# A change to a kernel

A Trainium2 kernel in raw Bass. Each change is traced through the code before it is run; then its result is given, and at the end why.

## The inputs

From the reference program:

~~~python
kernel_name = 'mk_hybrid_d1_jaxref_r8_484a71'
~~~

The reference program's inputs, by name, type and shape:

~~~text
L0_attn_a_x: float32 [4, 256, 512]
L0_attn_a_w_attn: float32 [1536, 512]
L0_attn_a_w_proj: float32 [512, 512]
L0_attn_a_adapter_wte: float32 [10, 512]
L0_attn_a_gating: float32 [1]
L0_attn_b_in_proj_w: float32 [18560, 512]
L0_attn_b_conv_w: float32 [10240, 1, 4]
L0_attn_b_conv_b: float32 [10240]
L0_attn_b_dt_bias: float32 [128]
L0_attn_b_A_log: float32 [128]
L0_attn_b_D: float32 [128]
L0_attn_b_norm_w: float32 [8192]
L0_attn_b_out_w: float32 [512, 8192]
L0_ffn_weight: float32 [512, 512]
L0_ffn_bias: float32 [512]
L0_ffn_centroids: float32 [64, 512]
L0_ffn_assignments: int32 [512]
~~~

## The kernel

This version passes the check below. Parts that the changes do not touch are left out, as marked.

~~~python
from contextlib import ExitStack
import numpy as np
import concourse.bass as bass
from concourse import mybir
F32 = mybir.dt.float32
F32R = mybir.dt.float32r
BF16 = mybir.dt.bfloat16
I32 = mybir.dt.int32
ALU = mybir.AluOpType
ACT = mybir.ActivationFunctionType
AX = mybir.AxisListType
P = 128
B, T, C = 4, 256, 512
ROWS = B * T
NT = ROWS // P
KT = C // P
EPS = 1e-5
MASKED = -1e30
HEADS, HD = 32, 16
SLOT = 32
HG = HEADS // 4
# ... lines 22 to 26 left out
MH, MP, MN, MG, MK = 128, 64, 128, 8, 4
PAIRS = MH // 2 // MG
NXT = MH * MP // P
GHEADS = MH // MG
BLK = 3 * P
GS = MH * MP // MG
def at_least(engine, semaphore, value):
    if isinstance(value, int) and value <= 0:
        return
    engine.wait_ge(semaphore, value)
def layernorm_stats(nc, dve, x, t, stats, mv, s, base):
    dve.bn_stats(stats[:, t, :], x[:, t, :]).then_inc(s["stat"], 1)
    dve.wait_ge(s["stat"], 2 * (base + t) + 1)
    dve.bn_aggr(mv[:, t, :], stats[:, t, :]).then_inc(s["stat"], 1)
def layernorm_rstd(pool, t, mv, mhalf, s, base):
    pool.wait_ge(s["stat"], 2 * (base + t + 1))
    pool.tensor_scalar(mv[:, t, 1:2], mv[:, t, 1:2], EPS, None, ALU.add).then_inc(s["veps"], 1)
    pool.wait_ge(s["veps"], base + t + 1)
    pool.tensor_tensor(mv[:, t, 1:2], mv[:, t, 1:2], mhalf[:, 0:1], ALU.pow).then_inc(s["rstd"], 1)
    pool.wait_ge(s["rstd"], base + t + 1)
    pool.tensor_scalar(mv[:, t, 0:1], mv[:, t, 0:1], mv[:, t, 1:2], -1.0, ALU.mult, ALU.mult).then_inc(s["shift"], 1)
class Shared:
    pass
def build_layernorm(nc, sh, ctx, tag, bank0, full, into=None):
# ... lines 51 to 54 left out
    ln.mv = ctx.enter_context(nc.sbuf_tensor(tag + "_mv", [P, NT, 2], F32))
    ln.xn = ctx.enter_context(nc.sbuf_tensor(tag + "_xn", [P, 2, C], F32))
# ... lines 57 to 64 left out
    def normalize_act(act, t):
        act.wait_ge(ln.s["shift"], t + 1)
        at_least(act, ln.s["turned"], t - 1)
        act.activation(ln.xn[:, t % 2, :], sh.x[:, t, :], ACT.Identity, scale=ln.mv[:, t, 1:2],
                       bias=ln.mv[:, t, 0:1]).then_inc(ln.s["xn"], 1)
    def turn_pe(pe, t):
        pe.wait_ge(ln.s["xn"], t + 1)
        at_least(pe, ln.s["lo"], t - 1)
# ... lines 73 to 95 left out
        last = pe.matmul(out, ll, rh, start=False, stop=(k == tiles - 1))
    return last
def setup(nc, sh, block, x_in):
# ... lines 99 to 104 left out
    def _(pool):
# ... lines 106 to 109 left out
        pool.affine_select(out=sh.ident[:, :], in_=sh.ident[:, :], compare_op=ALU.not_equal, fill=1.0,
                           base=0, pattern=[[-1, P]], channel_multiplier=1).then_inc(made, 1)
        pool.affine_select(out=sh.mask_qk[:, :], in_=sh.zeros[:, :], compare_op=ALU.is_ge, fill=MASKED,
                           base=0, pattern=[[-1, P]], channel_multiplier=1).then_inc(made, 1)
        pool.affine_select(out=sh.mask_kq[:, :], in_=sh.zeros[:, :], compare_op=ALU.is_ge, fill=MASKED,
                           base=0, pattern=[[1, P]], channel_multiplier=-1).then_inc(made, 1)
# ... lines 116 to 118 left out
def build_attention(nc, sh, ins):
    with ExitStack() as ctx:
        def sb(name, shape, dt=F32):
            return ctx.enter_context(nc.sbuf_tensor("att_" + name, shape, dt))
        sem = lambda name: sh.sem("att_" + name)
        ps, x = sh.ps, sh.x
        q_rows = sb("q_rows", [P, NT, HEADS, SLOT])
        kT = sb("kT", [P, HG, ROWS])
# ... lines 127 to 134 left out
        with inner:
# ... lines 136 to 156 left out
            def _(sp):
                for n, (c, k) in enumerate(chunks):
                    at_least(sp, w_lo_done, n - NRAW + 1)
# ... lines 160 to 186 left out
            def _(act):
# ... lines 188 to 213 left out
                for t in range(NT):
                    if t + 1 < NT:
                        at_least(act, proj, 3 * t)
# ... lines 217 to 235 left out
            def _(dve):
                def rope(t, which, out):
# ... lines 238 to 240 left out
                    co = cos[:, t % 2, :].unsqueeze(1).broadcast_to([P, HEADS, HD])
                    sn = sin[:, t % 2, :].unsqueeze(1).broadcast_to([P, HEADS, HD])
                    dve.wait_ge(proj, 3 * t + which + 1)
                    sc = 0.25 if which == 0 else 1.0
                    dve.scalar_tensor_tensor(out=rot[:, which, :, 0:HD // 2], in0=src[:, :, HD // 2:HD], scalar=-sc,
                                             in1=sn[:, :, 0:HD // 2], op0=ALU.mult, op1=ALU.mult)
                    dve.scalar_tensor_tensor(out=rot[:, which, :, HD // 2:HD], in0=src[:, :, 0:HD // 2], scalar=sc,
                                             in1=sn[:, :, HD // 2:HD], op0=ALU.mult, op1=ALU.mult)
                    dve.scalar_tensor_tensor(out=out, in0=src, scalar=sc, in1=co, op0=ALU.mult, op1=ALU.mult)\
# ... lines 250 to 262 left out
                for t in range(NT):
# ... lines 264 to 273 left out
                    at_least(dve, k_turned, 2 * (t - 1))
                    rope(t, 1, k_rows[:, t % 2, :, 0:HD])
            @block.tensor
            def _(pe):
# ... lines 278 to 293 left out
                def turn_k(t):
                    pe.wait_ge(rope2, 2 * t + 2)
                    for half in range(2):
                        at_least(pe, k_out, 2 * (t - 1) + half + 1)
# ... lines 298 to 323 left out
        units = [(b, hg, half) for b in range(B) for hg in range(HG) for half in range(HALVES)]
# ... lines 325 to 333 left out
        with ExitStack() as inner:
            q_round = inner.enter_context(nc.sbuf_tensor("att_q_round", [P, 2, HG, T], F32R))
            k_round = inner.enter_context(nc.sbuf_tensor("att_k_round", [P, 2, HG, T], F32R))
# ... lines 337 to 340 left out
            def _(act):
                for n in range(4 * B):
                    b = n // 4
                    if n % 4 == 0:
                        at_least(act, scored, HG * HALVES * (b - 1))
                    if n % 4 == 2:
                        act.copy(k_round[:, b % 2, :, :], kT[:, :, b * T:(b + 1) * T]).then_inc(k_rounded, 1)
# ... lines 348 to 351 left out
            def _(dve):
                for u, (b, hg, half) in enumerate(units):
                    dve.wait_ge(scored, u + 1)
                    k0, h0 = 2 * (u % 3), 4 * hg + 2 * half
                    for qt, cols in ((0, slice(0, P)), (1, slice(P, BLK))):
# ... lines 357 to 360 left out
            def _(pe):
                def turn_batch(b):
                    for n in range(4 * b, 4 * b + 4):
                        at_least(pe, q_out, n - 1)
                        turn_q(pe, n // 2, n % 2, ps[:, 6 + n % 2, :]).then_inc(q_turned, 1)
                turn_batch(0)
                for u, (b, hg, half) in enumerate(units):
# ... lines 368 to 370 left out
                    at_least(pe, maxed, u - 2)
                    for s in (2 * half, 2 * half + 1):
                        out, r = ps[:, 2 * (u % 3) + s % 2, :], slice(32 * s, 32 * s + 32)
                        pe.matmul(out[:, 0:P], q_round[r, b % 2, hg, 0:P], k_round[r, b % 2, hg, 0:P],
                                  start=True, stop=False, skip_group_check=True)
                        pe.matmul(out[:, P:BLK], q_round[r, b % 2, hg, P:T], k_round[r, b % 2, hg, :],
                                  start=False, stop=False, skip_group_check=True)
                    for s in (2 * half, 2 * half + 1):
                        last = pe.matmul(diagonals(ps[:, 2 * (u % 3) + s % 2, :]), sh.ident16[:, :],
                                         sh.mask_qk[:, :].unsqueeze(1).broadcast_to([P, 2, P]),
                                         start=False, stop=True, skip_group_check=True)
                    last.then_inc(scored, 1)
                    if hg == HG // 2 and half == 0 and b + 1 < B:
                        turn_batch(b + 1)
        qT = sb("qT", [P, 2, HG, T])
        probs = sb("probs", [P, 2, 4, BLK])
        yT = sb("yT", [P, 2, HG, T])
# ... lines 388 to 399 left out
        scored2, exped, pv, pv_out = sem("scored2"), sem("exped"), sem("pv"), sem("pv_out")
        aux, aux_free = sem("aux_filled"), sem("aux_free")
# ... lines 402 to 404 left out
        NI = B * HG
# ... lines 406 to 408 left out
        for b in range(B):
            t0, t1, i = 2 * b, 2 * b + 1, b * HG
            put(i, ("a_scores", t0))
            put(i + 1, ("a_turn", t0), ("a_scores", t1))
            put(i + 2, ("a_values", t0), ("a_turn", t1))
            put(i + 3, ("a_values", t1))
            put(i + HG + 1, ("y_turn", t0))
            put(i + HG + 2, ("y_turn", t1), ("y_turn2", t0))
            put(i + HG + 3, ("y_turn2", t1), ("project", t0))
            put(i + HG + 4, ("project", t1))
            if b + 1 < B:
                put(i + 5, ("q_turn", t0 + 2))
# ... lines 421 to 432 left out
        def _(sp):
            for k in range(KT):
                at_least(sp, wp_lo, k - 1)
# ... lines 436 to 445 left out
        def _(act):
            for i in range(n_steps):
                if i < NI:
                    act.wait_ge(scored2, i + 1)
                    at_least(act, pv, i - 1)
                    act.activation(probs[:, i % 2, :, :], ps[:, 0:4, 0:BLK], ACT.Exp).then_inc(exped, 1)
                for stage, t in side.get(i, []):
                    if stage == "a_scores":
                        act.wait_ge(aux_free, first_use[(stage, t)] + 1)
                        act.activation(ea[:, t % 2, :, :], ea[:, t % 2, :, :], ACT.Exp,
                                       scale=4.0 / float(np.sqrt(np.float32(C)))).then_inc(a_exp, 1)
        @block.vector
        def _(dve):
            def bank(n):
                return ps[:, 6 + n % 2, :]
            def run(stage, t):
                n = first_use[(stage, t)]
                dve.wait_ge(aux, n + uses[stage])
                if stage == "q_turn":
                    for half in range(2):
                        dve.tensor_copy(qT[:, (t // 2) % 2, 4 * half:4 * half + 4, (t % 2) * P:(t % 2 + 1) * P],
                                        heads_of_bank(bank(n + half))).then_inc(aux_free, 1)
                elif stage == "a_scores":
# ... lines 469 to 471 left out
                    dve.tensor_tensor(ea[:, t % 2, :, :], sc,
                                      am[:, t % 2, :].unsqueeze(2).broadcast_to([P, HEADS, NPRE]),
                                      ALU.subtract).then_inc(aux_free, 1)
                elif stage == "a_turn":
                    dve.tensor_copy(eaT[:, t % 2, :, :], bank(n)[0:8 * NPRE, :].rearrange("p (g c) -> p g c", g=PG))\
                       .then_inc(aux_free, 1)
# ... lines 478 to 481 left out
                    dve.tensor_scalar(asum[:, t % 2, :], asum[:, t % 2, :], gate[:, 0:1], None, ALU.mult)\
                       .then_inc(a_sum, 1)
                elif stage == "a_values":
                    dve.wait_ge(a_sum, 3 * t + 3)
                    dve.tensor_tensor(ya[:, t % 3, :, :], bank(n).rearrange("p (h d) -> p h d", d=HD),
                                      asum[:, t % 2, :].unsqueeze(2).broadcast_to([P, HEADS, HD]),
                                      ALU.mult).then_inc(aux_free, 1)
                elif stage == "y_turn":
                    half_of = [bank(n + half).rearrange("p (h c) -> p h c", c=SLOT) for half in range(2)]
                    hs = [slice(16 * half, 16 * half + 16) for half in range(2)]
                    for half in range(2):
                        dve.reciprocal(rsum[:, t % 2, hs[half]].unsqueeze(2), half_of[half][:, :, HD:HD + 1])\
                           .then_inc(y_inv, 1)
                    dve.wait_ge(y_inv, 2 * t + 2)
                    for half in range(2):
                        dve.tensor_tensor(y[:, t % 2, hs[half], :], half_of[half][:, :, 0:HD],
                                          rsum[:, t % 2, hs[half]].unsqueeze(2).broadcast_to([P, 16, HD]),
                                          ALU.mult).then_inc(aux_free, 1)
                    dve.wait_ge(aux_free, n + 2)
                    dve.tensor_tensor(y[:, t % 2, :, :], y[:, t % 2, :, :], ya[:, t % 3, :, :], ALU.add)\
                       .then_inc(y_ready, 1)
                elif stage == "y_turn2":
# ... lines 504 to 506 left out
                    dve.tensor_tensor(y_lo[:, t % 2, :, :], src, y_hi[:, t % 2, :, :].bitcast(F32), ALU.subtract)\
                       .then_inc(aux_free, 1)
                elif stage == "project":
                    dve.tensor_tensor(x[:, t, :], x[:, t, :], bank(n), ALU.add).then_inc(aux_free, 1)
            run("q_turn", 0)
            run("q_turn", 1)
            for i in range(n_steps):
# ... lines 514 to 516 left out
                if 1 <= i <= NI:
                    dve.wait_ge(pv, i)
                    dve.tensor_copy(yT[:, ((i - 1) // HG) % 2, (i - 1) % HG, :], ps[:, 4 + (i - 1) % 2, 0:T])\
# ... lines 520 to 523 left out
        def _(pe):
            def scores(i):
                b, hg = i // HG, i % HG
                if hg == 0:
                    pe.wait_ge(aux_free, first_use[("q_turn", 2 * b + 1)] + 2)
                at_least(pe, exped, i)
                for s in range(4):
                    out, r = ps[:, s, :], slice(32 * s, 32 * s + 32)
                    pe.matmul(out[:, 0:T], kT[r, hg, b * T:b * T + P], qT[r, b % 2, hg, :],
                              start=True, stop=False, skip_group_check=True)
                    pe.matmul(out[:, T:BLK], kT[r, hg, b * T + P:(b + 1) * T], qT[r, b % 2, hg, P:T],
                              start=False, stop=False, skip_group_check=True)
                for s in range(4):
                    last = pe.matmul(diagonals(ps[:, s, :]), sh.ident16[:, :],
                                     sh.mask_kq[:, :].unsqueeze(1).broadcast_to([P, 2, P]),
                                     start=False, stop=True, skip_group_check=True)
                last.then_inc(scored2, 1)
            def values(i):
                b, hg = i // HG, i % HG
                pe.wait_ge(exped, i + 1)
                at_least(pe, pv_out, i - 1)
                for s in range(4):
                    out, h = ps[32 * s:32 * s + 32, 4 + i % 2, 0:T], 4 * hg + s
                    pe.matmul(out, v[:, 2 * b, h, :], probs[:, i % 2, s, 0:T], start=True, stop=False)
                    last = pe.matmul(out[:, P:T], v[:, 2 * b + 1, h, :], probs[:, i % 2, s, T:BLK],
                                     start=False, stop=True)
                last.then_inc(pv, 1)
            def run(stage, t):
# ... lines 552 to 555 left out
                elif stage == "a_values":
                    pe.wait_ge(aux_free, first_use[("a_turn", t)] + 1)
# ... lines 558 to 561 left out
                elif stage == "project":
                    pe.wait_ge(wp_lo, KT)
                    pe.wait_ge(aux_free, first_use[("y_turn2", t)] + 1)
                for part in range(uses[stage]):
                    at_least(pe, aux_free, n + part - 1)
# ... lines 567 to 605 left out
def build_ffn(nc, sh, ins, tag, out=None):
    with ExitStack() as ctx:
        def sb(name, shape, dt=F32):
            return ctx.enter_context(nc.sbuf_tensor(f"{tag}_{name}", shape, dt))
        sem = lambda name: sh.sem(f"{tag}_{name}")
# ... lines 611 to 616 left out
        bias = sb("bias", [P, C])
# ... lines 618 to 620 left out
        logits_T = sb("logits_T", [NCL, ROWS])
        prob = sb("prob", [P, NT, NCL])
        row = sb("row", [P, 4, NT])
# ... lines 624 to 637 left out
        def _(sp):
# ... lines 639 to 642 left out
            sp.dma_start(bias[:, :], ins["ffn_bias"].partition_broadcast(P)).then_inc(misc, 16)
# ... lines 644 to 649 left out
        def _(pool):
            pool.memset(c_raw[:, :, :], 0.0).then_inc(made, 1)
            pool.iota(cluster_id[:, :], pattern=[[0, 1]], base=0, channel_multiplier=1,
# ... lines 653 to 668 left out
        def _(act):
# ... lines 670 to 684 left out
            act.activation(prob[:, :, :], prob[:, :, :], ACT.Exp, scale=1.0 / TEMPERATURE).then_inc(ex, 1)
            act.wait_ge(masked, 2)
            for t in range(NT):
                at_least(act, summed, t - 1)
                act.activation(bias_hit[:, t % 2, :], bias_m[:, :], ACT.Identity, scale=row[:, 3, t:t + 1])\
                    .then_inc(bias_hit_ready, 1)
        @block.vector
        def _(dve):
# ... lines 693 to 705 left out
            def wide(a):
                return a.unsqueeze(2).broadcast_to([P, NT, NCL])
            dve.wait_ge(turned, 1)
            dve.tensor_reduce(row[:, 0, :], lg, AX.X, ALU.max).then_inc(sm, 1)
            dve.wait_ge(sm, 1)
            dve.tensor_tensor(prob[:, :, :], lg, wide(row[:, 0, :]), ALU.subtract).then_inc(sm, 1)
            dve.wait_ge(ex, 1)
            dve.tensor_reduce(row[:, 1, :], prob[:, :, :], AX.X, ALU.add).then_inc(sm, 1)
            dve.wait_ge(sm, 3)
            dve.reciprocal(row[:, 2, :], row[:, 1, :]).then_inc(sm, 1)
            dve.wait_ge(sm, 4)
            dve.tensor_tensor(prob[:, :, :], prob[:, :, :], wide(row[:, 2, :]), ALU.mult).then_inc(sm, 1)
            dve.wait_ge(sm, 5)
            dve.tensor_reduce(best[:, :], prob[:, :, :].rearrange("p t c -> p c t"), AX.X, ALU.max).then_inc(sm, 1)
            dve.tensor_reduce(row[:, 0, :], prob[:, :, :], AX.X, ALU.max).then_inc(sm, 1)
            dve.wait_ge(sm, 7)
            dve.tensor_scalar(row[:, 3, :], row[:, 0, :], THRESHOLD, None, ALU.is_gt).then_inc(sm, 1)
# ... lines 723 to 730 left out
            dve.tensor_tensor(bias_m[:, :], mask[:, :], bias[:, :], ALU.mult).then_inc(masked, 1)
            dve.wait_ge(masked, 2)
            for t in range(NT):
                hit = row[:, 3, t:t + 1]
                dve.wait_ge(dense, t + 1)
                dve.scalar_tensor_tensor(out=part[:, t % 2, :], in0=ps[:, BANKS[t % 5], :], scalar=hit,
                                         in1=mask[:, :], op0=ALU.mult, op1=ALU.mult).then_inc(dense_read, 1)
# ... lines 738 to 741 left out
        def _(pe):
# ... lines 743 to 749 left out
            def dense_rows(t):
# ... lines 751 to 754 left out
                at_least(pe, dense_read, t - 4)
# ... lines 756 to 783 left out
AUX = ([("out", 0, i) for i in range(2)] + [("cb", b) for b in range(B)] + [("out", 0, i) for i in (2, 3)]
# ... lines 785 to 797 left out
def build_mixer(nc, sh, ins):
    with ExitStack() as ctx:
        def sb(name, shape, dt=F32):
            return ctx.enter_context(nc.sbuf_tensor("mix_" + name, shape, dt))
        sem = lambda name: sh.sem("mix_" + name)
        ps, x = sh.ps, sh.x
        w_stream, wo_stream = ins["w_in_stream"], ins["w_out_T"]
        cum_rows = nc.dram_tensor("cum_rows", (MH, ROWS), F32, kind="Internal").ap()
        xnT_hi = sb("xnT_hi", [P, KT, ROWS], F32R)
        xnT_lo = sb("xnT_lo", [P, KT, ROWS], F32R)
# ... lines 808 to 825 left out
        with ExitStack() as inner:
# ... lines 827 to 830 left out
            head = isb("head", [MH, 3])
            z, e, s1, w2, pl = (isb(n, [MH, ROWS]) for n in ("z", "e", "s1", "w2", "poly"))
            dt, da, cum, ones = (isb(n, [MH, ROWS]) for n in ("dt", "da", "cum", "ones"))
# ... lines 834 to 839 left out
            def _(sp):
                sp.dma_start(wd_raw[:, :, :].rearrange("p k c -> p (k c)"), w_stream[0, :, :]).then_inc(w_in, 16)
                sp.dma_start(head[:, 0:1], ins["dt_bias"].unsqueeze(1)).then_inc(c_in, 16)
                sp.dma_start(head[:, 1:2], ins["A_log"].unsqueeze(1)).then_inc(c_in, 16)
# ... lines 844 to 850 left out
                sp.dma_start(cum_rows, cum[:, :]).then_inc(moved, 16)
# ... lines 852 to 865 left out
            def _(act):
# ... lines 867 to 875 left out
                act.activation(head[:, 2:3], head[:, 1:2], ACT.Exp).then_inc(ex, 1)
                for half in range(2):
                    cols = slice(half * 512, (half + 1) * 512)
                    act.wait_ge(proj, half + 1)
                    act.activation(e[:, cols], ps[:, half, :], ACT.Abs, bias=head[:, 0:1]).then_inc(ex, 1)
                    act.activation(z[:, cols], ps[:, half, :], ACT.Relu, bias=head[:, 0:1]).then_inc(ex, 1)
                act.wait_ge(ex, 5)
                act.activation(e[:, :], e[:, :], ACT.Exp, scale=-1.0).then_inc(ex, 1)
            @block.vector
            def _(dve):
# ... lines 886 to 899 left out
                chained(dve.tensor_tensor(s1[:, :], s1[:, :], e[:, :], ALU.mult))
                chained(dve.tensor_tensor(w2[:, :], s1[:, :], s1[:, :], ALU.mult))
                chained(dve.tensor_scalar(pl[:, :], w2[:, :], 1.0 / 13.0, None, ALU.mult))
                for n in (11, 9, 7, 5, 3):
                    chained(dve.scalar_tensor_tensor(out=pl[:, :], in0=pl[:, :], scalar=1.0 / n, in1=w2[:, :],
                                                     op0=ALU.add, op1=ALU.mult))
                chained(dve.scalar_tensor_tensor(out=pl[:, :], in0=pl[:, :], scalar=1.0, in1=s1[:, :], op0=ALU.add,
                                                 op1=ALU.mult))
                chained(dve.scalar_tensor_tensor(out=dt[:, :], in0=pl[:, :], scalar=2.0, in1=z[:, :], op0=ALU.mult,
                                                 op1=ALU.add))
                chained(dve.tensor_scalar(da[:, :], dt[:, :], head[:, 2:3], -1.0, ALU.mult, ALU.mult))
                dve.wait_ge(made, 1)
                for b in range(B):
                    tb = slice(b * T, (b + 1) * T)
                    chained(dve.tensor_tensor_scan(cum[:, tb], ones[:, tb], da[:, tb], 0.0, ALU.mult, ALU.add))
                for n in range(4):
                    dve.wait_ge(turned, n + 1)
                    dst, scale = ((dt_rows, 1.0), (ncum_rows, -1.0))[n // 2]
                    dve.tensor_scalar(dst[:, 4 * (n % 2):4 * (n % 2) + 4, :],
                                      ps[:, 4 + n, :].rearrange("p (t h) -> p t h", h=MH), scale, None, ALU.mult)
# ... lines 920 to 940 left out
                    for j in range(4):
                        t = 4 * (n % 2) + j
                        last = pe.transpose(ps[:, 4 + n, j * P:(j + 1) * P], src[:, t * P:(t + 1) * P],
                                            sh.ident[:, :])
                    last.then_inc(turned, 1)
        wo_raw = sb("wo_raw", [P, 2, C])
        wo_hi, wo_lo = sb("wo_hi", [P, 4, C], F32R), sb("wo_lo", [P, 4, C], F32R)
# ... lines 948 to 953 stand in the diff
        decay = sb("decay", [P, 2, B, BLK])
        xT = sb("xT", [P, 2, ROWS])
        x_dt = sb("x_dt", [P, NT, P])
        gated = sb("gated", [P, 2, ROWS])
        g_hi, g_lo = sb("g_hi", [P, 4, ROWS], F32R), sb("g_lo", [P, 4, ROWS], F32R)
        square = sb("square", [P, ROWS])
        squares = sb("squares", [P, ROWS])
        ones1 = sb("ones1", [P, 1])
        table = sb("table", [P, 1])
        rstd = sb("rstd", [P, NT])
        u = sb("u", [P, NT, C])
# ... lines 965 to 974 stand in the diff
        rstd_done = sem("rstd_done")
        block = ctx.enter_context(nc.Block())
        def n_product(g, item):
            return LEAD + len(NEXT) * g + NEXT.index(item)
        def n_conv(g, item):
            return LEAD - 2 + len(CONVS) * g + CONVS.index(item)
        def n_gate(g, k):
# ... lines 982 to 992 left out
            return n_aux(g, ("out", k0 - 1, 3)) + 1 if k0 else n_aux(g, AUX[0]) - 2
        def aux_bank(at):
            return ps[:, 6 + at % 2, :]
        def aux_of(use):
            return aux_bank(AUX.index(use))
        def over_groups(engine, body):
            body(0, True, False)
# ... lines 1000 to 1007 stand in the diff
        @block.sync
        def _(sp):
            def load_w(n, at):
                at_least(sp, w_lo_done, n - RAW)
                sp.dma_start(w_raw[:, at % RAW, :], w_stream[bass.ds(n, 1), :, :]).then_inc(w_arrived[at % RAW], 16)
            def load_wo(g, k):
                at_least(sp, wo_lo_done, PAIRS * g + k - 1)
                sp.dma_start(wo_raw[:, k % 2, :], wo_stream[bass.ds(PAIRS * g + k, 1), :, :])\
                    .then_inc(wo_arrived[k % 2], 16)
            def load_spread(g, k, a):
                head = GHEADS * g + 2 * k + a
                at_least(sp, exped, head - 1)
                sp.dma_start(spread[:, a, :], cum_rows[bass.ds(head, 1), :].broadcast_to([P, ROWS]))\
# ... lines 1021 to 1026 stand in the diff
                for k in range(PAIRS):
                    more = not (last and k == PAIRS - 1)
                    mine = w[2 * k:2 * k + 2]
# ... lines 1030 to 1039 stand in the diff
                    load_w(LEAD + len(NEXT) * (g + dg) + j, LEAD + j)
            for n in range(RAW + 1, LEAD + 2):
                load_w(n, n)
            over_groups(sp, body)
        @block.gpsimd
        def _(pool):
            def split_w(n, at, uses):
                if not (isinstance(n, int) and n < 3):
# ... lines 1048 to 1050 left out
                one = ones1[:, 0:1].unsqueeze(2).broadcast_to([P, KT, P])
                pool.tensor_tensor(w_hi[:, at % 2, :, :], raw, one, ALU.mult).then_inc(w_hi_done, 1)
# ... lines 1053 to 1063 left out
            def gate_pair(g, k):
                pair = PAIRS * g + k
                for half in range(2):
# ... lines 1067 to 1069 left out
                    pool.tensor_tensor(gated[:, k % 2, cols], xT[:, k % 2, cols], gated[:, k % 2, cols], ALU.mult)\
# ... lines 1071 to 1073 left out
                    pool.wait_ge(g_hi_done, 2 * pair + half + 1)
                    pool.tensor_tensor(g_lo[:, k % 4, cols], gated[:, k % 2, cols],
                                       g_hi[:, k % 4, cols].bitcast(F32), ALU.subtract).then_inc(g_lo_done, 1)
            def add_square(g, k):
                if k:
                    pool.wait_ge(squared, PAIRS * g + k + 1)
                    pool.tensor_tensor(squares[:, :], squares[:, :], square[:, :], ALU.add).then_inc(summed, 1)
            def group_rstd(g, at):
                pool.wait_ge(aux_free, at)
                pool.tensor_tensor(rstd[:, :], rstd[:, :], sh.mhalf[:, 0:1].broadcast_to([P, NT]), ALU.pow)\
                    .then_inc(rstd_done, 1)
            def body(g, first, last):
                w = ahead(last)
                for k in range(PAIRS):
                    mine = w[2 * k:2 * k + 2]
                    for dg, j in mine[:1]:
                        split_ahead(g, dg, j)
                    if k:
                        add_square(g, k - 1)
                    elif not first:
                        add_square(g - 1, PAIRS - 1)
                    if k == 1 and not first:
                        group_rstd(g - 1, n_aux(g, ("var", 1)) + 1)
                    wo_low(g, k)
                    for dg, j in mine[1:]:
                        split_ahead(g, dg, j)
                    gate_pair(g, k)
# ... lines 1101 to 1106 stand in the diff
            over_groups(pool, body)
            add_square(MG - 1, PAIRS - 1)
            group_rstd(MG - 1, TAIL + 4 + 2)
        @block.scalar
        def _(act):
            def tap0(n_prod, dst, w, bias, half, bank=0):
                act.wait_ge(projected, 2 * (n_prod - 1) + half + 1)
                act.activation(dst[:, half * 512:(half + 1) * 512], ps[:, bank + half, :], ACT.Identity,
                               scale=w, bias=bias).then_inc(tapped, 1)
            def silu_conv(n_cv, dst):
                act.wait_ge(convolved, 6 * (n_cv + 1))
                act.activation(dst, dst, ACT.Silu).then_inc(silu_x, 1)
            def silu_gate(n_prod, dst):
                for half in range(2):
                    act.wait_ge(projected, 2 * (n_prod - 1) + half + 1)
                    act.activation(dst[:, half * 512:(half + 1) * 512], ps[:, half, :], ACT.Silu).then_inc(silu_g, 1)
            def cur_conv(item):
                c = CONVS.index(item)
                return cur[:, c * MK + MK - 1:c * MK + MK], cur[:, len(CONVS) * MK + c:len(CONVS) * MK + c + 1]
# ... lines 1126 to 1138 stand in the diff
                n = PAIRS * g + k + 1
                if not (first and k < 4):
                    act.wait_ge(aux, slots_free(g, k))
                act.wait_ge(wo_arrived[k % 2], 16 * (PAIRS // 2 * g + k // 2 + 1))
                raw = wo_raw[:, k % 2, :]
                act.activation(raw, raw, ACT.Identity, scale=cur_norm[:, k:k + 1]).then_inc(wo_scaled, 1)
                act.wait_ge(wo_scaled, n)
                act.activation(wo_hi[:, k % 4, :], raw, ACT.Identity).then_inc(wo_hi_done, 1)
# ... lines 1147 to 1153 left out
            def square_pair(g, k, first):
# ... lines 1155 to 1159 left out
                else:
                    at_least(act, summed, (PAIRS - 1) * g + k - 1)
                    act.activation(square[:, :], gated[:, k % 2, :], ACT.Square).then_inc(squared, 1)
            def load_exp():
                act.activation(table[:, :], ones1[:, :], ACT.Exp)
            def body(g, first, last):
                act.wait_ge(cur_ready, g + 1)
                for k in range(PAIRS):
                    has_next = not (last and k == PAIRS - 1)
                    buf = (k + 1) % 2
                    if has_next:
                        w, bias = cur_conv(("x", k + 1))
                        tap = lambda half: tap0(n_product(g, ("x", k + 1)), xT[:, buf, :], w, bias, half)
# ... lines 1173 to 1185 left out
                    exps(g, k, 1, range(B))
# ... lines 1187 to 1195 left out
                if not last:
                    for kind, dst in (("b", bT), ("c", cT)):
                        w, bias = cur_conv((kind, 0))
                        for half in range(2):
                            tap0(n_product(g, (kind, 0)), dst, w, bias, half)
                    for kind, dst in (("b", bT), ("c", cT)):
                        silu_conv(n_conv(g, (kind, 0)), dst[:, :])
                    load_exp()
            act.wait_ge(ones_made, 1)
            for n, dst in ((1, bT), (2, cT), (3, xT[:, 0, :])):
# ... lines 1206 to 1208 left out
            for n, dst in ((1, bT[:, :]), (2, cT[:, :]), (3, xT[:, 0, :])):
# ... lines 1210 to 1214 left out
        def _(dve):
            def conv_taps(n_cv, dst, w, half, bank=0):
                dve.wait_ge(tapped, 2 * n_cv + half + 1)
                d = dst[:, half * 512:(half + 1) * 512].rearrange("p (b t) -> p b t", t=T)
                src = ps[:, bank + half, :].rearrange("p (b t) -> p b t", t=T)
                for shift in range(1, MK):
# ... lines 1221 to 1223 left out
                    dve.scalar_tensor_tensor(out=d[:, :, shift:T], in0=src[:, :, 0:T - shift],
                                             scalar=w[:, MK - 1 - shift:MK - shift], in1=d[:, :, shift:T],
                                             op0=ALU.mult, op1=ALU.add).then_inc(convolved, 1)
            def scale_x(before, first_head):
                for half in range(2):
                    dve.wait_ge(aux, before + half + 1)
                    dtb = dt_rows[:, 4 * half:4 * half + 4, bass.ds(first_head, 2)]
                    dve.tensor_tensor(x_dt[:, 4 * half:4 * half + 4, :].rearrange("p t (h c) -> p t h c", c=MP),
                                      aux_bank(half).rearrange("p (t h c) -> p t h c", t=4, c=MP),
                                      dtb.unsqueeze(3).broadcast_to([P, 4, 2, MP]), ALU.mult).then_inc(aux_free, 1)
# ... lines 1234 to 1258 stand in the diff
                    dve.tensor_copy(u[:, t, :], aux_bank(i)).then_inc(aux_free, 1)
                else:
                    dve.tensor_tensor(u[:, t, :], u[:, t, :], aux_bank(i), ALU.add).then_inc(aux_free, 1)
            def take_outs(g, k, which, first):
                if first and k < 2:
                    return
                if k in (2, 3) and 0 in which and not first:
                    dve.wait_ge(u_read, 2 * g - 3 + k)
                for i in which:
                    take_out(n_aux(g, ("out", k, i)) - i, i, 4 * (k % 2) + i, k in (2, 3))
            def variance(before):
                for half in range(2):
                    dve.wait_ge(aux, before + half + 1)
                    dve.tensor_scalar(rstd[:, 4 * half:4 * half + 4], aux_bank(half)[:, 0:4],
                                      1.0 / GS, EPS, ALU.mult, ALU.add).then_inc(aux_free, 1)
            def add_row(t):
                return dve.scalar_tensor_tensor(out=x[:, t, :], in0=u[:, t, :], scalar=rstd[:, t:t + 1],
                                                in1=x[:, t, :], op0=ALU.mult, op1=ALU.add)
            def add_to_x(g, half, taken):
                dve.wait_ge(rstd_done, g + 1)
                dve.wait_ge(aux_free, taken)
# ... lines 1280 to 1282 left out
            def body(g, first, last):
                if not first:
                    dve.wait_ge(exped, GHEADS * g)
                    dve.wait_ge(wo_scaled, PAIRS * g)
                    dve.wait_ge(convolved, 6 * n_conv(g, CONVS[0]))
                dve.tensor_copy(cur[:, :], consts[:, bass.ds(g, 1), :].rearrange("p a c -> p (a c)"))
                dve.tensor_copy(cur_norm[:, :], norm_w[:, bass.ds(g, 1), :].rearrange("p a k -> p (a k)"))
                dve.tensor_copy(cur_ncum[:, :, :], ncum_rows[:, :, bass.ds(GHEADS * g, GHEADS)]).then_inc(cur_ready, 1)
                dve.wait_ge(cur_ready, g + 1)
# ... lines 1292 to 1298 stand in the diff
                        add_to_x(g - 1, k - 2, n_aux(g, ("out", 1, 3)) + 1)
                    if k == 0:
                        take_outs(g, k, (0, 1), first)
                    if k == 0:
                        take_cb(g, (0, 1))
                    if has_next:
# ... lines 1305 to 1317 stand in the diff
                        dve.wait_ge(aux_free, n_aux(g, ("cb", B - 1)) + 1)
                    mix(g, k, 0)
                    mix(g, k, 1)
                    take_outs(g, k, (2, 3), first)
                    d_col = len(CONVS) * (MK + 1) + k
                    for half in range(2):
                        dve.wait_ge(y_done, 2 * pair + half + 1)
                        cols = slice(half * 512, (half + 1) * 512)
                        dve.scalar_tensor_tensor(out=xT[:, k % 2, cols], in0=xT[:, k % 2, cols],
                                                 scalar=cur[:, d_col:d_col + 1], in1=ps[:, 4 + half, :],
                                                 op0=ALU.mult, op1=ALU.add).then_inc(y_skip, 1)
                if not last:
                    for kind, dst in (("b", bT), ("c", cT)):
                        for half in range(2):
                            conv_taps(n_conv(g, (kind, 0)), dst, cur_w((kind, 0)), half)
                        if kind == "b":
                            scale_x(n_aux(g, ("x", PAIRS - 1, 0)), GHEADS * g + GHEADS)
            for n, dst in ((1, bT), (2, cT), (3, xT[:, 0, :])):
# ... lines 1336 to 1341 stand in the diff
            variance(TAIL + 4)
            for t in range(4, NT):
                take_out(TAIL + 2, t, t, False)
                if t == 4:
                    dve.wait_ge(rstd_done, MG)
                add_row(t - 4)
            dve.wait_ge(aux_free, TAIL + 2 + NT)
            for t in range(4, NT):
                add_row(t)
        @block.tensor
        def _(pe):
# ... lines 1353 to 1367 left out
            def turn_x(uses, conv, buf):
                pe.wait_ge(silu_x, conv + 1)
                for half in range(2):
                    at_least(pe, aux_free, uses + half - 1)
# ... lines 1372 to 1376 left out
            def out_rows(uses, pairs, s0, t, wait):
# ... lines 1378 to 1380 left out
                pe.wait_ge(aux_free, uses - 1)
# ... lines 1382 to 1390 left out
            def sum_squares(g, uses):
                pe.wait_ge(summed, (PAIRS - 1) * (g + 1))
                for half in range(2):
                    pe.wait_ge(aux_free, uses + half - 1)
                    for j in range(4):
                        t = 4 * half + j
                        last = pe.matmul(aux_bank(half)[:, j:j + 1], squares[:, t * P:(t + 1) * P],
                                         ones1[:, :], start=True, stop=True)
                    last.then_inc(aux, 1)
            def y_of_pair(g, k, first):
                pair = PAIRS * g + k
                at_least(pe, y_skip, 2 * pair)
# ... lines 1403 to 1415 stand in the diff
                if k == 0:
                    return LEAD_AUX if first else n_aux(g, AUX[0])
                return n_aux(g, ("x", k - 1, 1)) + 1
            def b_dot_c(g):
                pe.wait_ge(silu_x, n_conv(g, CONVS[0]))
                for b in range(B):
# ... lines 1422 to 1430 stand in the diff
                    before[0] = ("conv", n_conv(g - 1, CONVS[-1]))
                for k in range(PAIRS):
                    has_next = not (last and k == PAIRS - 1)
                    if k == 0:
                        out_with(g, k, (0, 1), first)
                    if has_next:
                        next_product(g, ("x", k + 1))
# ... lines 1438 to 1469 left out
def build(nc, ins, out):
    with ExitStack() as ctx:
        sh = Shared()
        sh.enter = ctx.enter_context
        sh.held = []
        def sem(name):
            sh.held.append(nc.alloc_semaphore(name=name))
            return sh.held[-1]
        sh.sem = sem
        sb = lambda name, shape, dt=F32: ctx.enter_context(nc.sbuf_tensor(name, shape, dt))
        sh.ps = ctx.enter_context(nc.psum_tensor("ps", [P, 8, 512], F32))
        sh.x = sb("x", [P, NT, C])
        sh.ident, sh.ident16 = sb("ident", [P, P]), sb("ident16", [P, P], BF16)
        sh.zeros = sb("zeros", [P, P], BF16)
        sh.mask_qk, sh.mask_kq = sb("mask_qk", [P, P], BF16), sb("mask_kq", [P, P], BF16)
        sh.mhalf = sb("minus_half", [P, 1])
        sh.x_arrived = [sh.sem(f"x_arrived{t}") for t in range(NT)]
# ... lines 1487 to 1494 left out
def rope_tables():
    theta = (1.0 / np.float32(10000.0) ** (np.arange(0, HD, 2, dtype=np.float32) / np.float32(HD))).astype(np.float32)
    angle = np.outer(np.arange(T, dtype=np.float32), theta).astype(np.float32)
# ... lines 1498 to 1500 left out
def mixer_arrays(a):
    tiles = a["L0_attn_b_in_proj_w"].reshape(-1, P, KT, P).transpose(0, 3, 2, 1)
    taps = a["L0_attn_b_conv_w"].reshape(-1, P, MK)
    bias = a["L0_attn_b_conv_b"].reshape(-1, P)
# ... lines 1505 to 1507 left out
    columns = lambda tiles_: np.concatenate([taps[t] for t in tiles_] + [bias[t][:, None] for t in tiles_], axis=1)
    skip = np.repeat(a["L0_attn_b_D"].reshape(MG, PAIRS, 2), MP, axis=2)
    consts = np.zeros((MG, P, WCOLS), np.float32)
    for g in range(MG):
# ... lines 1512 to 1514 left out
        consts[g, :, len(CONVS) * (MK + 1):] = skip[g].T
    return {
        "w_in_stream": tiles[order].reshape(len(order), P, KT * P),
        "w_out_T": a["L0_attn_b_out_w"].T.reshape(NXT, P, C),
# ... lines 1519 to 1524 left out
def kernel(**inputs):
    import concourse.bacc as bacc
# ... lines 1527 to 1529 left out
    arrays = {
        "x": a["L0_attn_a_x"].reshape(ROWS, C),
        "w_attn_T": a["L0_attn_a_w_attn"].T,
        "w_proj_T": a["L0_attn_a_w_proj"].T,
        "prefix_T": a["L0_attn_a_adapter_wte"].T.reshape(KT, P, NPRE).transpose(1, 0, 2),
        "gating": a["L0_attn_a_gating"],
        "cos": cos, "sin": sin,
        "w_ffn_T": a["L0_ffn_weight"].T,
        "centroids_T": a["L0_ffn_centroids"].T.reshape(KT, P, NCL).transpose(1, 0, 2),
        "ffn_bias": a["L0_ffn_bias"],
        "assignments": a["L0_ffn_assignments"],
        **mixer_arrays(a),
    }
    nc = bacc.Bacc("TRN2", target_bir_lowering=False, num_devices=1)
    ins, given = {}, {}
    for name, v in arrays.items():
        v = np.ascontiguousarray(v)
        given["in_" + name] = v
        ins[name] = nc.dram_tensor("in_" + name, v.shape, mybir.dt.from_np(v.dtype), kind="ExternalInput").ap()
    out = nc.dram_tensor("out_rows", (ROWS, C), F32, kind="ExternalOutput").ap()
    build(nc, ins, out)
    r = run_bass_kernel_spmd(nc, [given], core_ids=[0])
    return r.results[0]["out_rows"].reshape(B, T, C)
~~~

## The check

Each version is built for the chip and then run in the instruction-level simulator with its race detector on. The run must end, and the outputs must be finite and agree with the reference within bounds. A version can fail by a data race, a semaphore race, a deadlock, NaN or inf, wrong values, a read of memory that it has not written, or a refusal by the build. The simulator fills memory that was never written with NaN and refuses most reads of bytes that still belong to an earlier tile. The race detector takes semaphore waits and drains, with what follows from them, as order. Queue order serves between TensorE's matmuls and transposes, except in the row-tile case below; on another engine it does not order a compute instruction's write after an earlier compute instruction's read, whatever the distance. It also counts as data races, when nothing orders them, two engines on one PSUM bank and 32-partition quadrant, reads included; two matmuls from different row tiles of one tiling mode into one bank and quadrant; and two Pool instructions in which different Q7 cores both read or both write the same 16 partitions, the cores being counted from each operand's start partition. A wait on an engine's compute instruction covers its earlier compute instructions. Most reads of SBUF or PSUM bytes last written under another tensor's name are refused, padding included.

## Change 1, to the kernel above

~~~diff
--- before.py
+++ after.py
@@ -948,6 +948,7 @@
         cur = sb("cur", [P, WCOLS])
         cur_norm = sb("cur_norm", [P, PAIRS])
         cur_ncum = sb("cur_ncum", [P, NT, GHEADS])
+        past = sb("past", [P, BLK], BF16)
         bT, cT = sb("bT", [P, ROWS]), sb("cT", [P, ROWS])
         spread = sb("spread", [P, 2, ROWS])
         cb = sb("cb", [P, B, BLK])
@@ -965,10 +966,10 @@
         wo_arrived = [sem(f"wo_arrived{n}") for n in range(2)]
         wo_scaled, wo_hi_done, wo_lo_done = sem("wo_scaled"), sem("wo_hi_done"), sem("wo_lo_done")
         spread_in = [sem(f"spread_in{a}") for a in range(2)]
-        ones_made, cur_ready = sem("ones_made"), sem("cur_ready")
+        ones_made, past_made, cur_ready = sem("ones_made"), sem("past_made"), sem("cur_ready")
         tapped, convolved = sem("tapped"), sem("convolved")
         silu_x, silu_g = sem("silu_conv"), sem("silu_gate")
-        exped, selected, mixed, y_done = sem("exped"), sem("selected"), sem("mixed"), sem("y_done")
+        exped, mixed, y_done = sem("exped"), sem("mixed"), sem("y_done")
         aux, aux_free, u_read = sem("aux"), sem("aux_free"), sem("u_read")
         y_skip, y_gated, g_hi_done, g_lo_done = sem("y_skip"), sem("y_gated"), sem("g_hi_done"), sem("g_lo_done")
         squared, summed = sem("squared"), sem("squares_summed")
@@ -1000,8 +1001,6 @@
             with engine.Fori(1, MG - 1) as g:
                 body(g, False, False)
             body(MG - 1, False, True)
-        def blocks(ap):
-            return ap.rearrange("p (a c) -> p a c", c=P)
         def ahead(last):
             n = len(items(last))
             return [(0, j) for j in range(2, n)] + ([] if last else [(1, 0), (1, 1)])
@@ -1021,6 +1020,7 @@
                     .then_inc(spread_in[a], 16)
             def body(g, first, last):
                 if first:
+                    load_wo(g, 0)
                     load_spread(g, 0, 0)
                     load_spread(g, 0, 1)
                 w = ahead(last)
@@ -1030,10 +1030,10 @@
                     for dg, j in mine[:1]:
                         load_w(LEAD + len(NEXT) * (g + dg) + j, LEAD + j)
                     if more:
+                        load_wo(g, k + 1)
                         load_spread(g, k + 1, 0)
                     for dg, j in mine[1:]:
                         load_w(LEAD + len(NEXT) * (g + dg) + j, LEAD + j)
-                    load_wo(g, k)
                     if more:
                         load_spread(g, k + 1, 1)
                 for dg, j in w[2 * PAIRS:]:
@@ -1101,6 +1101,11 @@
                 for dg, j in w[2 * PAIRS:]:
                     split_ahead(g, dg, j)
             pool.memset(ones1[:, :], 1.0).then_inc(ones_made, 1)
+            pool.memset(past[:, :], 1.0).then_inc(past_made, 1)
+            pool.wait_ge(past_made, 1)
+            diagonal = past[:, :].rearrange("p (a c) -> p a c", c=P)[:, 0::2, :]
+            pool.affine_select(out=diagonal, in_=diagonal, compare_op=ALU.is_ge, fill=0.0, base=0,
+                               pattern=[[0, 2], [1, P]], channel_multiplier=-1).then_inc(past_made, 1)
             pool.wait_ge(ones_made, 1)
             for n in range(4, LEAD + 2):
                 split_w(n, n, raw_uses(n))
@@ -1126,13 +1131,13 @@
             def exps(g, k, a, batches):
                 hc = 2 * k + a
                 if batches[0] == 0:
-                    act.wait_ge(selected, GHEADS * g + hc + 1)
+                    act.wait_ge(spread_in[a], 16 * (PAIRS * g + k + 1))
+                    at_least(act, y_done, 2 * (PAIRS * g + k))
                 for b in batches:
-                    last = act.activation(decay[:, a, b, 2 * P:BLK], spread[:, a, b * T + P:(b + 1) * T],
-                                          ACT.Exp, bias=cur_ncum[:, 2 * b, hc:hc + 1])
-                    for i in range(2):
-                        diag = decay[:, a, b, i * P:(i + 1) * P]
-                        last = act.activation(diag, diag, ACT.Exp, bias=cur_ncum[:, 2 * b + i, hc:hc + 1])
+                    act.activation(decay[:, a, b, 0:T], spread[:, a, b * T:(b + 1) * T],
+                                   ACT.Exp, bias=cur_ncum[:, 2 * b, hc:hc + 1])
+                    last = act.activation(decay[:, a, b, T:BLK], spread[:, a, b * T + P:(b + 1) * T],
+                                          ACT.Exp, bias=cur_ncum[:, 2 * b + 1, hc:hc + 1])
                 if batches[-1] == B - 1:
                     last.then_inc(exped, 1)
             def scale_wo(g, k, first):
@@ -1234,25 +1239,16 @@
             def cur_w(item):
                 c = CONVS.index(item)
                 return cur[:, c * MK:(c + 1) * MK]
-            def causal(g, k, a, first):
-                head = GHEADS * g + 2 * k + a
-                dve.wait_ge(spread_in[a], 16 * (PAIRS * g + k + 1))
-                at_least(dve, y_done, 2 * (PAIRS * g + k))
-                for half in range(2):
-                    last = dve.tensor_tensor(decay[:, a, 2 * half:2 * half + 2, 0:T].rearrange("p b (i c) -> p b i c", c=P),
-                                             spread[:, a, half * 512:(half + 1) * 512]
-                                             .rearrange("p (b i c) -> p b i c", i=2, c=P),
-                                             sh.mask_kq[:, :].unsqueeze(1).unsqueeze(1).broadcast_to([P, 2, 2, P]),
-                                             ALU.min)
-                last.then_inc(selected, 1)
             def mix(g, k, a):
                 head = GHEADS * g + 2 * k + a
                 dve.wait_ge(exped, head + 1)
-                dve.tensor_tensor(decay[:, a, :, :], decay[:, a, :, :], cb[:, :, :], ALU.mult).then_inc(mixed, 1)
+                dve.scalar_tensor_tensor(out=decay[:, a, :, :], in0=decay[:, a, :, :], scalar=1.0, in1=cb[:, :, :],
+                                         op0=ALU.min, op1=ALU.mult).then_inc(mixed, 1)
             def take_cb(g, batches):
                 for b in batches:
                     dve.wait_ge(aux, n_aux(g, ("cb", b)) + 1)
-                    dve.tensor_copy(cb[:, b, :], aux_of(("cb", b))[:, 0:BLK]).then_inc(aux_free, 1)
+                    dve.tensor_tensor(cb[:, b, :], aux_of(("cb", b))[:, 0:BLK], past[:, :], ALU.mult)\
+                        .then_inc(aux_free, 1)
             def take_out(before, i, t, fresh):
                 dve.wait_ge(aux, before + i + 1)
                 if fresh:
@@ -1292,7 +1288,6 @@
                 for k in range(PAIRS):
                     has_next = not (last and k == PAIRS - 1)
                     pair = PAIRS * g + k
-                    causal(g, k, 0, first)
                     if k:
                         scale_x(n_aux(g, ("x", k - 1, 0)), GHEADS * g + 2 * k)
                     if not first and k in (2, 3):
@@ -1305,13 +1300,10 @@
                         conv_taps(n_conv(g, ("x", k + 1)), xT[:, (k + 1) % 2, :], cur_w(("x", k + 1)), 0)
                     if k == 0:
                         take_cb(g, (2, 3))
-                        causal(g, k, 1, first)
                     if k == 1 and not first:
                         variance(n_aux(g, ("var", 0)))
                     if has_next:
                         conv_taps(n_conv(g, ("x", k + 1)), xT[:, (k + 1) % 2, :], cur_w(("x", k + 1)), 1)
-                    if k:
-                        causal(g, k, 1, first)
                     if k:
                         take_outs(g, k, (0, 1), first)
                     if k == 0:
@@ -1336,6 +1328,7 @@
                 for half in range(2):
                     conv_taps(n - 1, dst, lead_w[:, (n - 1) * MK:n * MK], half, 2 if n == 2 else 0)
             scale_x(0, 0)
+            dve.wait_ge(past_made, 2)
             over_groups(dve, body)
             for t in range(4):
                 take_out(TAIL, t, t, False)
@@ -1403,13 +1396,12 @@
                 pe.wait_ge(mixed, GHEADS * g + 2 * k + 2)
                 pe.wait_ge(aux_free, x_ready(g, k, first))
                 for half in range(2):
-                    for a in range(2):
-                        for b in (2 * half, 2 * half + 1):
+                    for b in (2 * half, 2 * half + 1):
+                        for a in range(2):
                             out = ps[64 * a:64 * a + 64, 4 + half, (b % 2) * T:(b % 2 + 1) * T]
-                            m = blocks(decay[:, a, b, :])
-                            pe.matmul(out.rearrange("p (a c) -> p a c", c=P),
-                                      x_dt[:, 2 * b, 64 * a:64 * a + 64], m[:, 0::2, :], start=True, stop=False)
-                            last = pe.matmul(out[:, P:T], x_dt[:, 2 * b + 1, 64 * a:64 * a + 64], m[:, 1, :],
+                            m = decay[:, a, b, :]
+                            pe.matmul(out, x_dt[:, 2 * b, 64 * a:64 * a + 64], m[:, 0:T], start=True, stop=False)
+                            last = pe.matmul(out[:, P:T], x_dt[:, 2 * b + 1, 64 * a:64 * a + 64], m[:, T:BLK],
                                              start=False, stop=True)
                     last.then_inc(y_done, 1)
             def x_ready(g, k, first):
@@ -1422,9 +1414,9 @@
                     at_least(pe, aux_free, n_aux(g, ("cb", b)) - 1)
                     out = aux_of(("cb", b))
                     t0 = b * T
-                    pe.matmul(blocks(out[:, 0:BLK])[:, 0::2, :], bT[:, t0:t0 + P],
-                              blocks(cT[:, t0:t0 + T]), start=True, stop=False, skip_group_check=True)
-                    pe.matmul(out[:, P:2 * P], bT[:, t0 + P:t0 + T], cT[:, t0 + P:t0 + T], start=False, stop=True,
+                    pe.matmul(out[:, 0:T], bT[:, t0:t0 + P], cT[:, t0:t0 + T], start=True, stop=False,
+                              skip_group_check=True)
+                    pe.matmul(out[:, T:BLK], bT[:, t0 + P:t0 + T], cT[:, t0 + P:t0 + T], start=False, stop=True,
                               skip_group_check=True).then_inc(aux, 1)
             def body(g, first, last):
                 if not first:
~~~

### Trace

**Step 1, the hunks in order.**
- `past` is added: [P, 384] BF16, 768 bytes per partition. `past_made` is added and `selected` is removed.
- The helper `blocks` is removed.
- sync: `load_wo(0,0)` moves ahead of the loop, and `load_wo(g,k+1)` replaces `load_wo(g,k)`, now ahead of `load_spread(g,k+1,0)`.
- gpsimd: a memset and an `affine_select` build `past`.
- scalar `exps`: it waits on `spread_in` and `y_done`, with two activations per batch straight from `spread`.
- vector: `causal` and its three calls go. `mix` becomes min with 1.0, then multiply. `take_cb` multiplies by `past`. A wait `past_made >= 2` is added.
- tensor: `y_of_pair` swaps the a and b loops and uses contiguous slices. `b_dot_c` writes 0:T and T:BLK.

**Step 2, do the three layouts agree?** In `b_dot_c`, `out[:, 0:T]` holds source tile 0 against times 0..255, and `out[:, T:BLK]` holds source tile 1 against times 128..255. In `exps`, columns 0:T take `spread` from `b*T` with bias `cur_ncum[:, 2*b]`. Columns T:BLK take `spread` from `b*T+P` with bias `2*b+1`. In `y_of_pair`, `m[:,0:T]` pairs with `x_dt[:,2*b]` into all 256 columns, and `m[:,T:BLK]` pairs with `x_dt[:,2*b+1]` into columns 128..255. For b=3 the last read is spread 896..1023, inside ROWS=1024. The three agree.

**Step 3, the mask.** Diagonal blocks are now columns 0:128 and 256:384. `[:, 0::2, :]` of three blocks picks 0 and 2. The select value is `c - p` (pattern `[[0,2],[1,P]]`, multiplier -1): it keeps where time >= source and fills 0.0 elsewhere. Block 1 stays 1.0, correct because its time is always later. `past_made` goes to 1 at the memset, is waited on by gpsimd, then goes to 2. The vector engine waits for 2 before the first `take_cb`. The memset covers all 384 columns under the name `past`, so no read lacks a writer.

**Step 4, PSUM bits.** `b_dot_c` starts with `start=True`, which clears the bank's bits and sets columns 0..255. The second matmul has `start=False` on 256..383, where the bits are clear, so it overwrites. The Trainium skill's "PSUM — Partial Sum Buffer" gives exactly this rule. For `y_of_pair`, half 0: b=0,a=0 clears bank 4 on quadrants 0-1, writes 0..255 and accumulates on 128..255. Then a=1 uses quadrants 2-3. Then b=1,a=0 clears bank 4 quadrants 0-1 again, when b=0's sum there is already complete; clearing bits leaves data. No open group is cut. All 128 rows are used, so no row tiles differ.

**Step 5, operands.** `take_cb` has one PSUM input and one BF16 SBUF input, with FP32 out to SBUF. `mix` has both inputs in SBUF from partition 0. The gpsimd additions touch only SBUF. The activations read and write 256 and 128 columns, equal sizes on both sides. Nothing is illegal here.

**Step 6, decay reuse.** Who orders the scalar write of `decay[:, a]` after earlier users? `at_least(act, y_done, 2 * (PAIRS * g + k))`: for g=0,k=0 it is 0 and skipped. For k=1 it is 2, both halves of pair 0; for g=7,k=7 it is 126. The tensor engine had waited `mixed >= GHEADS*g+2k+2` before those matmuls, so the old in-place `mix` is ordered as well. The `exped` increment on the last activation covers the earlier ones.

**Step 7, spread.** The scalar engine waits `16*(PAIRS*g+k+1)` on `spread_in[a]`. The next load into that slot waits `exped >= head-1`. For k=0 to 1, a=0: head=2, wait 1, so head 0 is finished. The removed vector reader needed protection through `selected`; it no longer exists. Successive increments of one `spread_in` are separated by that chain, so the count is unambiguous.

**Step 8, what did the removed causal waits protect?** `scale_x` rewrites `x_dt` and formerly followed causal's `y_done` wait. The skip loop at the end of pair k-1 waits `y_done >= 2*pair+half+1`, which reaches both halves, so `x_dt` readers are finished. `take_cb` rewrites `cb` after the previous group's `mix` reads. The same skip-loop wait, through the tensor engine's `mixed` wait, orders it. `cur_ncum` is rewritten after `exped >= GHEADS*g`. The k=0 wait for the last cb before `mix` remains.

**Step 9, what did `selected` give the scalar engine?** It carried vector progress. Tap writes to `xT[(k+1)%2]` must also follow the gpsimd gate read of pair k-1, which `selected` never supplied. So another wait must already carry it, and that gate follows the skip. The scalar lines around the tap are left out, so this rests on inference. The new `y_done` wait retains the tensor order.

**Step 10, sync order.** Trip k=0: `load_wo(0,1)` has threshold 0. Trip k=1: `load_wo(0,2)` needs `wo_lo_done >= 1`, pair 0, whose slot 0 it takes. Trip k=7 of g=1: `load_wo(1,8)` is row 16 and needs 15, so pair 14 is done, the last user of slot 0. Group 2 then finds its pair 0 loaded, and the next issue is pair 17. In the last group k=7 issues none: 64 loads in all. Scalar waits of `16*(4g+k//2+1)` match the parity counts. Can it block `load_spread(g,k+1,0)` for ever? It needs wo_low of pair k-1, whose raw data and spread were issued by trip k-2. `load_w` items keep their earlier order. `slots_free` looks back to earlier outputs. No printed dependency needs the k+1 spread.

**Step 11, space.** The growth is 768 bytes. `w_raw`'s count `RAW` and several allocations are left out, so a byte total cannot be formed. The printed large buffers already make the region full, which leaves a small risk. Other users of `blocks` could only stand in left-out lines; every printed one is replaced.

**Step 12, values of the unmasked exponential.** `cum` falls with time, because `da = -dt*exp(A_log)`. Above the diagonal the exponent is positive, over at most 127 steps. With a dt near 0.7 and a factor of 1 it is near 89, about where FP32 overflows; a larger factor gives inf. Does inf spread? `mix` takes `min` with 1.0 first, giving 1.0, then multiplies by a cb that is exactly 0. No inf*0 arises. For time >= source the exponent is at most 0, so min changes nothing beyond rounding. The stored `decay` may hold inf on the way. The printed check asks for finite outputs, and only an intermediate finite check would object. The `A_log` draw is not shown.

**Step 13, weighing.** Layout, accumulation bits and slot counts close. The riskiest new access is the scalar write of `decay`, closed by `at_least(act, y_done, 2 * (PAIRS * g + k))`. The leading remaining risk is overflow to inf in `decay`, neutralised by `op0=ALU.min`; next come space and unseen scalar ordering. The forecast is a pass.

Verdict before the run: it passes the check (chance of passing: 77 in 100).

### Result

The version produced NaN or inf.

~~~text
NonfiniteError: dt.float32@mix_spread_set:[[2048, 128], [1, 256]]_acted has 1453 nonfinite elements, 4.4342041015625%
~~~

## Trying a fix

Step 12 found this overflow. The message's 256 columns and partition step 2048, `2 * ROWS`, name the first `ACT.Exp` on `spread`; 1453 is 4.43% of 128×256. The second can overflow likewise. Exponents must be bounded before `ACT.Exp`; `ACT.Abs` then scale -1.0 keeps causal ones.

~~~diff
--- before.py
+++ after.py
@@ -971,4 +971,5 @@
         silu_x, silu_g = sem("silu_conv"), sem("silu_gate")
         exped, mixed, y_done = sem("exped"), sem("mixed"), sem("y_done")
+        distance = [sem(f"distance{a}") for a in range(2)]
         aux, aux_free, u_read = sem("aux"), sem("aux_free"), sem("u_read")
         y_skip, y_gated, g_hi_done, g_lo_done = sem("y_skip"), sem("y_gated"), sem("g_hi_done"), sem("g_lo_done")
@@ -1136,7 +1137,10 @@
                 for b in batches:
                     act.activation(decay[:, a, b, 0:T], spread[:, a, b * T:(b + 1) * T],
-                                   ACT.Exp, bias=cur_ncum[:, 2 * b, hc:hc + 1])
-                    last = act.activation(decay[:, a, b, T:BLK], spread[:, a, b * T + P:(b + 1) * T],
-                                          ACT.Exp, bias=cur_ncum[:, 2 * b + 1, hc:hc + 1])
+                                   ACT.Abs, bias=cur_ncum[:, 2 * b, hc:hc + 1])
+                    act.activation(decay[:, a, b, T:BLK], spread[:, a, b * T + P:(b + 1) * T],
+                                   ACT.Abs, bias=cur_ncum[:, 2 * b + 1, hc:hc + 1]).then_inc(distance[a], 1)
+                act.wait_ge(distance[a], B * (PAIRS * g + k) + batches[-1] + 1)
+                part = decay[:, a, batches[0]:batches[-1] + 1, :]
+                last = act.activation(part, part, ACT.Exp, scale=-1.0)
                 if batches[-1] == B - 1:
                     last.then_inc(exped, 1)
~~~

`ACT.Exp` now receives only nonpositive arguments, so it cannot overflow; causal exponents keep their value, and the zeros in `cb` remove the others. The wait orders the in-place read after both `ACT.Abs` writes, and `exped` still follows every read of `spread`. Each slot counts four increments per pair. The risks are two more semaphores, left-out calls of `exps` whose batches are likely contiguous and ascending, and a race that the overflow hid. A pass is likely. Chance of passing: 85 in 100.

The patched version passed the check.

The run confirms that bounding the exponent removes the fault; the patched version was not run on a chip. `ACT.Abs` with scale -1.0 bounds the exponent in both column ranges, at the price of a further scalar pass and a wait per call of `exps`. Its counts rely on left-out calls with contiguous, ascending batches, as the forecast admitted. `op0=ALU.min` in `mix` now has nothing left to bound beyond rounding; no run tested its removal.

## Why change 1 failed

The check lists NaN or inf as a failure without limiting it to outputs, and here it rejects inf at the `ACT.Exp` activation that writes it. Before the change, `causal` applied `ALU.min` with `sh.mask_kq` ahead of the Exp, so no masked exponent could overflow.

Where the overflow gives +inf, only the checker objects, by the code: min(inf, 1.0) is 1.0, and `cb` is exactly 0 there. The patch then removes an inf that the outputs would not have shown. Not run on a chip.

The trace in hindsight. Step 12 reached the cause and then dismissed it, with "only an intermediate finite check would object". It took the check to look at outputs alone, although the list of failures sets no such limit. Step 13 then called the overflow "neutralised by `op0=ALU.min`", an instruction that runs on the vector engine after the Exp has already produced inf.

The printed diff was enough to raise the alarm: it removes a bound ahead of the Exp, and the new `min` with 1.0 has a purpose only if `decay` exceeds 1.

Step 11 is also unsound: it says that a byte total cannot be formed and yet that the buffers "already make the region full". The failing version got as far as the simulator, so space was not its fault. The counts in steps 6, 7 and 10 hold on recounting, and the patched version passed with those waits unchanged.

To carry over. When a change moves a mask from before an Exp to after it, bound the exponent wherever a position that is no longer masked can overflow, and treat an overflow there as a failure under a check that looks at intermediate results, even if a later min and a zero factor discard it.
